# A change to a kernel

A Trainium2 kernel in Tile. Each change is traced through the code before it is run; then its result is given, and at the end why.

## The inputs

From the reference program:

~~~python
kernel_name = 'mk_gnn_resnorm_d1_gnn_r16_4ca5b6'
~~~

The reference program's inputs, by name, type and shape:

~~~text
x: float32 [3125, 768]
src: int32 [53125]
dst: int32 [53125]
edge_type_3: int32 [53125]
L0_gnn_W1: float32 [3, 768, 768]
L0_gnn_q1: float32 [768, 4]
L0_gnn_k1: float32 [768, 4]
L0_gnn_b1: float32 [768]
L0_gnn_W2: float32 [3, 768, 768]
L0_gnn_q2: float32 [768, 1]
L0_gnn_k2: float32 [768, 1]
L0_gnn_b2: float32 [768]
~~~

## The kernel

This version passes the check below. Parts that the changes do not touch are left out, as marked.

~~~python
from bisect import bisect_right
from contextlib import ExitStack
import concourse.bass as bass
import concourse.tile as tile
from concourse import mybir
from concourse._compat import with_exitstack
from concourse.masks import make_identity
F32 = mybir.dt.float32
F32R = mybir.dt.float32r
F16 = mybir.dt.float16
BF = mybir.dt.bfloat16
I32 = mybir.dt.int32
AF = mybir.ActivationFunctionType
ALU = mybir.AluOpType
AX = mybir.AxisListType
# ... lines 16 to 18 left out
P = 128
NEG_SLOPE = 0.2
EPS = 1e-16
LN_EPS = 1e-5
BIG = float(2**100)
NOWHERE = 1 << 13
REACH = 64
assert 2 * REACH == P
GRP = 8
class Counted:
    def __init__(self, engine):
        self.engine, self.cycles, self.done = engine, 0, []
    def add(self, i, to, moving):
        n = 1
        for k in to.shape[1:]:
            n *= k
        if moving.dtype == F32:
            n *= 4
            if to.shape[0] <= 32:
                n //= 4
        self.cycles += max(n, 64)
        self.done.append((self.cycles, i.ins.name))
        return i
    def matmul(self, to, weights, moving, **more):
        return self.add(self.engine.matmul(to, weights, moving, **more), to, moving)
    def transpose(self, to, a, unit):
        return self.add(self.engine.transpose(to, a, unit), to, a)
    def before(self, cycles):
        i = bisect_right(self.done, (cycles, "~"))
        return self.done[i - 1][1] if i else None
def _index(ap):
    return bass.IndirectOffsetOnAxis(ap=ap, axis=0)
SL = 17
CAP = SL * P
# ... lines 53 to 60 stand in the diff
CUT = 8
STEPS2 = {"first": (8.4, 9, 9.05, 11.3, 11.35, 17.4),
          "second": (16.35, 17.5, 17.55, 19.8, 19.85, 25.9),
          "f": (-4, 5),
          "marks": 3,
          "h": (26.1, 26.45, 28.4, 28.5, 34.52, 34.6, 34.62),
          "d": ((37, 38.5, 16), (43.2, 45.2, 20), (45.5, 47, 16), (51.7, 53.7, 20)),
          "second0": (13.3, 13.35, 13.4, 13.5, 13.6, 13.65),
# ... lines 69 to 75 left out
STEPS3 = {"f": -13,
          "marks": -5,
# ... lines 78 to 97 left out
):
# ... lines 99 to 105 left out
    HALF = D // 2
    l1, l2 = layers
    H1 = l1["H"]
    F1 = D // H1
    EP = 125
    ET = E // EP
    assert EP * ET == E and D % P == 0 and H1 == 4 and l2["H"] == 1 and R == 3
    RW = D + 4
    HW = RW // 2
    EARLY = 6
    GB = NB - 4
    NX = 14
    CW = F1 + 1
    LL = FRONT + E + BACK
    NK = (NB - 1) * SL + SLF
    V, S, G, T = nc.vector, nc.scalar, nc.gpsimd, Counted(nc.tensor)
    OOB = float(1 << 20)
    dram = ctx.enter_context(tc.tile_pool(name="fdram", bufs=1, space=DRAM))
    keep = ctx.enter_context(tc.tile_pool(name="keep", bufs=1))
# ... lines 125 to 134 left out
    row = keep.tile([P, P], F32, name="frow")
    G.iota(row, pattern=[[1, P]], base=0, channel_multiplier=0, allow_small_or_imprecise_dtypes=True)
    col = keep.tile([P, 1], F32, name="fcol")
    G.iota(col, pattern=[[0, 1]], base=0, channel_multiplier=1, allow_small_or_imprecise_dtypes=True)
    rel3 = keep.tile([P, R, 3], F32, name="rel3")
    for r in range(R):
        V.memset(rel3[:, r, :], float(r))
    starts = keep.tile([1, 3, 32], I32, name="starts")
# ... lines 143 to 148 left out
    V.tensor_copy(cols[:, 0:1], col)
    bad = keep.tile([1, 2], F32, name="bad")
    oidx = keep.tile([P, 1], I32, name="oidx")
    flag = keep.tile([1, 1], I32, name="flag")
    ridx = keep.tile([P, NB, SL], I32, name="ridx")
    rfirst = keep.tile([P, len(first_rows), SL], I32, name="rfirst")
    dl = keep.tile([P, NB, SL], F32, name="fdl")
# ... lines 156 to 160 left out
    PIECES1 = [(0, i * HW, HW) for i in range(4)] + [(1, 0, HW), (1, HW, WB - HW)]
    PIECES2 = [(i * HW, min(HW, 2 * (D + R) - i * HW)) for i in range(4)]
# ... lines 163 to 171 left out
    class Buffers:
        def __init__(self, more):
            w = [("W", i) for i in range(R * DT)]
            self.waiting = w[:DT] + [("x", b) for b in range(2)]
            for m in range(DT // 2, R * DT // 2):
                self.waiting += w[2 * m:2 * m + 2] + [("T", 2 * m), ("T", 2 * m + 1)]
            self.waiting.append(("x", 2))
# ... lines 179 to 184 left out
        def free(self, *key):
            self.spare.append(self.at.pop(key))
            self.go()
        def go(self):
            while self.waiting and (self.spare or self.waiting[0][0] == "x"):
                kind, i = key = self.waiting.pop(0)
                if kind == "x" and i < 2:
                    x_load(i, share[6 + 2 * i])
                    continue
                if kind == "x":
# ... lines 195 to 199 left out
                    continue
# ... lines 201 to 207 left out
    def x_load(b, row):
        xs[b] = row[:, :D]
# ... lines 210 to 215 left out
    def prepare(work, pools, wide, half):
        def tile_(dt):
            return work.tile([EP, ET], dt, name="e", bufs=6)
        di, si, ti = tile_(I32), tile_(I32), tile_(I32)
# ... lines 220 to 235 left out
        V.tensor_scalar(dB, di, BIG, None, op0=ALU.mult)
# ... lines 237 to 247 left out
        V.scalar_tensor_tensor(rx, si, float(R), ti, op0=ALU.mult, op1=ALU.add)
# ... lines 249 to 294 left out
    def weights_kq(buf, work, psum, kqr, kqs, split, piece, rows_out, more):
# ... lines 296 to 302 left out
        def turn(m):
# ... lines 304 to 322 left out
            for c in (range(2) if m != 2 else (1, 0)):
                i = 2 * m + c
                hi, lo = (w[:, :, :F1] for w in heads(t + c, r))
                own = buf["W", i].rearrange("p (h f) -> p h f", h=H1)
# ... lines 327 to 382 left out
    def base(b):
        return SLF + (b - 1) * SL if b else 0
    def slots(b):
        return SL if b else SLF
# ... lines 387 to 463 left out
        to, n = ((D, 4), (RW + D, 2))[c]
# ... lines 465 to 484 left out
        to = tab1[b * P * R:(b + 1) * P * R, :].rearrange("(p r) f -> p r f", r=R)
# ... lines 486 to 500 left out
    def phase1(pre, work, psum, left, due, more):
        st = a_st
# ... lines 503 to 526 left out
        def c_next(b):
# ... lines 528 to 530 left out
            lim = work.tile([P, 1], F32, name="lim", bufs=2)
            V.tensor_scalar(lim, n, float(P), float(N), op0=ALU.add, op1=ALU.min)
            V.tensor_scalar(m, nx, 1.0 / BIG, lim, op0=ALU.mult, op1=ALU.min)
            own = work.tile([P, 1], F32, name="own", bufs=2)
# ... lines 535 to 544 left out
            low = work.tile([P, 1], I32, name="low", bufs=2)
# ... lines 546 to 548 left out
        def a_last():
# ... lines 550 to 553 left out
            V.tensor_single_scalar(more[:, 1:2], n_all[0:1, NB - 2:NB - 1], float(N - P), op=ALU.is_gt)
# ... lines 555 to 564 left out
        def a_q(b):
            s = st[b]
            a = 0
            for t in s["parts"]:
                n = min(t.shape[-1], CAP - a)
                V.tensor_scalar(t[:, :n], t[:, :n], cols[:, b:b + 1], None, op0=ALU.is_equal)
                a += n
        def a_oh(b):
            s = st[b]
            s["oh"] = work.tile([P, SL, R * 3], F32, name="oh", bufs=2)
            V.tensor_tensor(s["oh"], rel[:, b, :, None].to_broadcast([P, SL, R * 3]),
                            rel3.rearrange("p r s -> p (r s)")[:, None, :].to_broadcast([P, SL, R * 3]),
                            op=ALU.is_equal)
        def a_q2(b):
            s = st[b]
# ... lines 580 to 582 left out
            for j in range(SL):
                T.matmul(pq[:, j // hs, (j % hs) * nq:(j % hs + 1) * nq], s["sT"][j],
                         s["q"], start=True, stop=True)
            s["pq"] = pq
        def a_q3(b):
            s = st[b]
# ... lines 589 to 592 left out
            for c in range(2):
                n = min(hs, SL - c * hs)
                V.tensor_tensor(tq[:, c * hs:c * hs + n],
                                pq[:, c, :n * nq].rearrange("p (j h k) -> p j h k", j=n, h=H1),
                                s["oh"][:, c * hs:c * hs + n, None, :].to_broadcast([P, n, H1, R * 3]), op=ALU.mult)
            V.tensor_reduce(pall[:, b], tq, AX.X, ALU.add)
# ... lines 599 to 617 left out
        def w_load(i):
            if i == 0:
                for s, name in ((0, "k"), (1, "q")):
                    nc.sync.dma_start(kq2[:, s, :], l2[name].rearrange("f h -> h f").to_broadcast([P, D]))
            r, t = divmod(i, DT)
# ... lines 623 to 625 left out
        def w_split(i):
            w = w2.pop(i)
            r, t = divmod(i, DT)
# ... lines 629 to 632 left out
            for s in range(2):
                j = work.tile([P, D], BF, name="w2j", bufs=1)
                V.scalar_tensor_tensor(j, w, 1.0, kq2[:, s, :], op0=ALU.mult, op1=ALU.mult,
# ... lines 636 to 644 left out
        def when(n, f, *a):
            ev.setdefault(n, []).append((f, a))
# ... lines 647 to 677 left out
        for p, (r, f, n) in enumerate(((0, 0, HW), (0, HW, D - HW), (1, 0, HW), (1, HW, D - HW))):
# ... lines 679 to 681 left out
        for n in range(2, max(max(ev), 6 * NB) + 1):
# ... lines 683 to 687 left out
            while len(due) > (n < 6 * NB - EARLY - 1):
                d_row(outs[len(outs_used) % len(outs)], work, *due.pop(0))
                outs_used.append(0)
    def w2_rows():
        return extra.rearrange("p n f -> p (n f)")[:, :DT * D].rearrange("p (t f) -> p t f", t=DT)
    def w2_load(i):
        t, p = divmod(64 * i, P)
        nc.sync.dma_start(w2_rows()[p:p + 64, t], l2["W"][WHOLE, 64 * i:64 * i + 64, :])
    def phase2(work, psum):
        bias1 = work.tile([P, F1], F32, name="fbias1", bufs=1)
        def bias_load():
            for h in range(H1):
                nc.sync.dma_start(bias1[32 * h:32 * h + 32],
                                  l1["b"][None, h * F1:(h + 1) * F1].to_broadcast([32, F1]))
# ... lines 702 to 712 left out
        st = {}
        blk = {}
        landed = {}
        def row_at(k):
            t, i = ring[k % len(ring)]
            return t[:, i, :]
        def gather(k):
            b, j = slot(k)
            i = gather_rows(row_at(k), tab1, b, j)
            paced(i, 2, b, j, -5.5)
# ... lines 723 to 731 stand in the diff
            nc.sync.dma_start(f[:H1 * (e - a)], at(ed_d, 3, a * P - REACH - 1, [[P, e - a], [0, H1], [1, W3 + 1]],
                                                   start(b, regs)))
        def alpha(b, u):
            if u == 0:
                st["a", b] = work.tile([P, SL, H1], F32, name="a", bufs=2)
            a = st["a", b]
            i, e = (0, CUT + 1) if u == 0 else (CUT + 1, slots(b))
            for i_, e_, g in stretches(ring, lambda j: base(b) + j, i, e):
                key = g.rearrange("p n (h f) -> p n h f", h=H1)[:, :, :, F1]
                V.tensor_add(a[:, i_:e_], pall[:, b, i_:e_], key)
                V.memset(key, 1.0)
            V.scalar_tensor_tensor(als[b % 2][:, 1 + i:1 + e], a[:, i:e], NEG_SLOPE, a[:, i:e], op0=ALU.mult, op1=ALU.max)
            al, to = als[b % 2], near[b % 2]
            n = max(i, 1)
            V.tensor_copy(to[:REACH, n - 1:e - 1], al[:REACH, 1 + n:1 + e])
            n = min(e, SL - 1)
            V.tensor_copy(to[P - REACH:, 1 + i:1 + n], al[P - REACH:, 1 + i:1 + n])
# ... lines 749 to 755 stand in the diff
            a, e_ = part(b, u)
            n = H1 * (e_ - a)
            pa, f = st["pa", b, u], st.pop(("f", b, u))[:n]
            F = work.tile([H1 * (SL - CUT), W3], F32, name="F", bufs=1)[:n]
            V.tensor_tensor_scan(F, f[:, 0:W3], pa[:n, P - REACH:2 * P + REACH], -3e38, op0=ALU.add, op1=ALU.max)
            B = work.tile([H1 * (SL - CUT), P + REACH], F32, name="B", bufs=1)[:n]
            V.tensor_tensor_scan(B[:, ::-1], f[:, REACH + 1:W3 + 1][:, ::-1], F[:, REACH:][:, ::-1], -3e38,
                                 op0=ALU.add, op1=ALU.max)
            e = st["e", b, u] = work.tile([H1 * (SL - CUT), P], F32, name="e", bufs=2)[:n]
            V.tensor_sub(e, pa[:n, P:2 * P], B[:, :P])
            S.activation(e, e, AF.Exp)
        def back(b, u):
            e = st.pop(("e", b, u))
# ... lines 769 to 820 stand in the diff
        to2, part2 = (pall[:, c * 7:(c + 1) * 7].rearrange("p b j h -> p (b j h)")[:, :NB * SL].rearrange(
            "p (b j) -> p b j", b=NB) for c in range(2))
        def moves():
            V.tensor_scalar(first_row, n_all[:, :NB], float(R), None, op0=ALU.mult)
            V.tensor_sub(moved[:, 1:], first_row[:, :NB - 1], first_row[:, 1:])
            V.tensor_single_scalar(moved[:, 1:], moved[:, 1:], float(P * R), op=ALU.add)
            V.tensor_copy(to2, ridx)
        def move(b):
            V.tensor_scalar(part2, ridx, first_row[:, b:b + 1], moved[:, b:b + 1], op0=ALU.is_ge, op1=ALU.mult)
            V.tensor_add(to2, to2, part2)
            if b == NB - 1:
                V.tensor_scalar(rfirst, to2[:, :len(first_rows)], NP * R - 1, None, op0=ALU.min)
        def moved_all():
# ... lines 834 to 849 stand in the diff
            s["ey"] = ey.rearrange("p c (w f) -> p (c w) f", w=2)[:, :, :F1]
            S.activation(s["ey"], s["y"], AF.Exp)
        def busy(n):
            po = banks[0]
            for _ in range(n):
                T.matmul(po[:, :P], ident, ident, start=True, stop=True)
        def turned(s, c):
            if c == 0:
                for t in range(4):
                    T.transpose(s["pt"][:, 0, t * P:(t + 1) * P], s["y"][:, t, :P], ident)
                return
            for t in range(2):
                T.transpose(s["pt"][:, 1, t * P:(t + 1) * P], s["rest"][:, t * P:(t + 1) * P], ident)
# ... lines 863 to 876 left out
        def low_parts(s, c):
# ... lines 878 to 882 left out
            for (to, rest), (high, _) in zip(rests(s, 1), rests(s, 0)):
# ... lines 884 to 908 left out
        def d_products(b):
            s = blk[b]
            hT = s["hT"]
            for p, (f, n) in enumerate(PIECES2):
                po = s["po", p] = banks[p % 2]
                i = 0
                for t in range(DT):
                    for k, w in ((0, 0), (0, 1), (1, 0)):
                        T.matmul(po[:, :n], hT[:, k, t, :], weights[0][w][:, t, f:f + n], start=(i == 0),
# ... lines 918 to 925 left out
        def d_row(b, p):
            s = blk[b]
            po = s["po", p]
            r, c = divmod(p, 2)
            n = HW if c == 0 else D + 1 - HW
            S.copy(rows[r][:, c * HW:c * HW + n], po[:, :n])
            if b == NB - 1:
                f = slice(c * HW, (c + 1) * HW)
# ... lines 934 to 936 left out
        def d_tail(b, p):
            s = blk[b]
            po = s.pop(("po", p))
            n = D + 1 - HW
            if p == 1:
                t = tails[b % 2]
                V.tensor_copy(t[:, 0:1], po[:, n:n + 1])
                V.tensor_copy(q2f[:, b, 0:2], po[:, n + 1:n + 3])
                nc.sync.dma_start(s["rows"][:, WHOLE, D:], t)
            if p == 3:
                V.tensor_copy(q2f[:, b, 2:3], po[:, n:n + 1])
# ... lines 948 to 953 stand in the diff
        late = 15
        when(base(late), moves)
        for i in range(NB - 1):
            when(base(late) + STEPS2["move"] + i * (NB - 1 - late) * SL / (NB - 2), move, i + 1)
        when(NK + 1, moved_all)
        for b in range(NB):
            at_0 = base(b + 1) - SL
            when(max(at_0 + STEPS2["marks"], 0.5), marks, b)
            for u, name in enumerate(("first", "second")):
                when(max(at_0 + STEPS2["f"][u], 0.1 + 0.1 * u), f_load, b, u)
                for d, f in zip(STEPS2[name], (alpha, turn, scan, back, weigh, sums)):
                    if b > 0:
                        when(at_0 + d, f, b, u)
                if b == 0:
                    for d, f in zip(STEPS2["second0" if u else name], (alpha, turn, scan, back, weigh, sums)):
                        if u == 1 or f is not sums:
                            when(d, f, b, u)
                    if u == 0:
                        for i, d in enumerate(STEPS2["sums0"]):
                            when(d, sums, b, u, i)
# ... lines 974 to 976 left out
            for i, (a, e, m) in enumerate(STEPS2["d"]):
# ... lines 978 to 984 left out
            assert n == 72
        ev += [(k, -1, gather, (k,)) for k in range(NK)]
        ev += [(NK + 12, len(ev) + b, x_load3, (b,)) for b in range(len(xbs))]
        for i in range(D // 64):
            when(base(NB - 1) + STEPS2["w2"] + 0.3 * i, w2_load, i)
        for k, _, f, a in sorted(ev, key=lambda e: e[:2]):
# ... lines 991 to 993 left out
    def phase3(work, psum):
# ... lines 995 to 1004 left out
        blk = {b: {} for b in range(NB)}
        st = {}
# ... lines 1007 to 1010 left out
        def places(b):
            w = [list(x) for x in NARROW[:slots(b)]]
            w[-1] += range(w[-1][-1] + 1, 8)
            return [(j, x[0]) for j, x in enumerate(w)] + [(j, t) for j, x in enumerate(w) for t in x[1:]]
        def runs(b):
            o = places(b)
            a = 0
            while a < len(o):
                e, (j, t) = a, o[a]
                while e < len(o) and o[e] == (j + e - a, t):
# ... lines 1021 to 1023 left out
        def turns(b):
            o = [[x for x in sorted(places(b)) if x[1] // 2 == t] for t in range(4)]
            return [[x[i] for x in o if i < len(x)] for i in range(max(map(len, o)))]
        def row_at(k):
            t, i = ring[k % len(ring)]
            return t[:, i, :]
        near = work.tile([P, NB, SL], F32, name="near", bufs=1)
        V.tensor_single_scalar(near, dl, 255.0, op=ALU.min)
        whole = work.tile([P, 2, NB, SL], F32, name="whole", bufs=1)
        V.tensor_scalar(whole[:, 0], rel, float(WHOLE), 256.0, op0=ALU.is_equal, op1=ALU.mult)
        V.tensor_scalar(whole[:, 1], whole[:, 0], -1.0, 256.0, op0=ALU.mult, op1=ALU.add)
        for u in range(2):
            V.tensor_add(whole[:, u], whole[:, u], near)
        n_places = max(len(places(b)) for b in range(2))
        code = work.tile([P, NB, n_places], F32, name="code", bufs=1)
        for g, b in ((slice(0, 1), 0), (slice(1, NB), 1)):
            for a, e, j, t in runs(b):
                V.tensor_single_scalar(code[:, g, a:e], whole[:, t % 2, g, j:j + e - a], -16.0 * t, op=ALU.add)
        wide = [min(x[0], 6) for x in NARROW]
        asked = work.tile([P, NB, SL], F32, name="asked", bufs=1)
        V.scalar_tensor_tensor(asked, rel, 256.0, near, op0=ALU.mult, op1=ALU.add)
# ... lines 1045 to 1049 left out
        for r in range(R):
            V.tensor_single_scalar(node[:, r], row[:, :span], 256.0 * r, op=ALU.add)
# ... lines 1052 to 1055 left out
        for k in range(2):
            V.tensor_single_scalar(wanted[:, 16 * k:16 * k + 16], row[:, :16], 256.0 * k, op=ALU.add)
        half = work.tile([P, 2], F32, name="half", bufs=1)
        hi = work.tile([P, 1], I32, name="hi", bufs=1)
        V.tensor_copy(hi, col)
        V.tensor_single_scalar(hi, hi, 16, op=ALU.bitwise_and)
        V.tensor_single_scalar(half[:, 1:2], hi, 0.0, op=ALU.is_gt)
        V.tensor_single_scalar(half[:, 0:1], hi, 0.0, op=ALU.is_equal)
# ... lines 1064 to 1069 left out
        def gather(k):
            b, j = slot(k)
            i = gather_rows(row_at(k), tab2, b, j)
            paced(i, 3, b, j, 4, j % 4 == 1)
            landed[b, j] = i.ins.name
        def f_load(b):
            s = blk[b]
            s["f"] = exbuf.tile([H1 * (SL - CUT), W3 + 1], F32, name="f", bufs=2)[:SL]
# ... lines 1078 to 1083 left out
        def a_q2(b):
            s = blk[b]
            pq = s["pq"] = bank
            T.matmul(pq[:, :R * P], one, s["qd"].rearrange("p r n -> p (r n)"), start=True, stop=True)
        def a_q3(b, a, e):
# ... lines 1089 to 1092 left out
            for j in range(a, e):
# ... lines 1094 to 1096 left out
                V.scalar_tensor_tensor(junk, node[:, :, :n], asked[:, b, j:j + 1], q[:, :, n0:n0 + n],
                                       op0=ALU.is_equal, op1=ALU.mult, accum_out=s["qe"][:, j:j + 1])
        def a_alpha(b):
            s = blk[b]
            a = work.tile([P, SL], F32, name="a", bufs=2)
            for i, e, g in stretches(ring, lambda j: base(b) + j, 0, slots(b)):
                V.tensor_add(a[:, i:e], s["qe"][:, i:e], g[:, :, D])
            if slots(b) < SL:
                V.tensor_copy(a[:, slots(b):], s["qe"][:, slots(b):])
            al = als[b % 2]
            V.scalar_tensor_tensor(al[:, 1:SL + 1], a, NEG_SLOPE, a, op0=ALU.mult, op1=ALU.max)
            V.tensor_copy(next_to[b % 2][:REACH, :SL - 1], al[:REACH, 2:SL + 1])
            V.tensor_copy(next_to[b % 2][P - REACH:, 1:], al[P - REACH:, 1:SL])
        def a_turn(b):
            pa = blk[b]["pa"] = psum.tile([P, 512], F32, name="pa", bufs=1)
            T.transpose(pa[:SL, P:2 * P], als[b % 2][:, 1:SL + 1], ident)
            T.transpose(sides(pa[:SL]), next_to[b % 2], ident)
        def a_scan(b):
            s = blk[b]
            pa, f = s["pa"], s["f"]
            F = work.tile([SL, W3], F32, name="F", bufs=1)
            V.tensor_tensor_scan(F, f[:, 0:W3], pa[:SL, P - REACH:2 * P + REACH], -3e38, op0=ALU.add, op1=ALU.max)
# ... lines 1119 to 1122 left out
            V.tensor_sub(s["e"], pa[:SL, P:2 * P], B[:, :P])
# ... lines 1124 to 1126 left out
        def a_back(b):
            s = blk[b]
            T.transpose(s["pa"][:, 3 * P:3 * P + SL], s["e"], ident[:SL, :SL])
        def marks(b):
            n = len(places(b))
            o = blk[b]["marks"] = work.tile([P, 32, 32], F32, name="marks", bufs=2)
            V.tensor_tensor(o[:, :n], wanted[:, None, :].to_broadcast([P, n, 32]),
                            code[:, b, :n, None].to_broadcast([P, n, 32]), op=ALU.is_equal)
        def weigh(b):
            o = blk[b]["marks"]
            p = blk[b]["pa"][:, 3 * P:3 * P + SL]
            at_ = places(b)
            a = 0
            while a < len(at_):
                e, j = a, at_[a][0]
                while e < len(at_) and at_[e][0] == j + e - a:
                    e += 1
                u = o[:, a:e]
                V.tensor_tensor(u, u, p[:, j:j + e - a, None].to_broadcast([P, e - a, 32]), op=ALU.mult)
                a = e
        def sums(b, i):
            s = blk[b]
            if i == 0:
                s["acc"] = [psum.tile([P, 2, 512], F32, name=f"acc{u}", bufs=1) for u in range(2)]
            at_ = places(b)
            for o in turns(b)[i:i + 1]:
                for c in range(2):
                    for j, w in o:
                        u = w % 2
                        t = w // 2
                        own = [x for x in sorted(at_) if x[1] == w]
                        m = T.matmul(s["acc"][u][32 * t:32 * t + 32, c, :HALF + 2 * c], s["marks"][:, at_.index((j, w)), :],
                                     row_at(base(b) + j)[:, c * HALF:][:, :HALF + 2 * c], start=((j, w) == own[0]),
                                     stop=((j, w) == own[-1]))
                        tc.declare_no_dep(m.ins, landed[b, j], reason="the scores of this slot wait for its rows")
        def r_own(b, c):
# ... lines 1163 to 1165 left out
            S.activation(s["A"][:, c], s["acc"][0][:, c, :HALF], AF.Identity, scale=half[:, 1:2])
        def r_other(b, c):
            s = blk[b]
            V.scalar_tensor_tensor(s["A"][:, c], s["acc"][1][:, c, :HALF], half[:, 0:1], s["A"][:, c],
                                   op0=ALU.mult, op1=ALU.add)
        def r_zc(b):
            s = blk[b]
            s["z"] = work.tile([P, 2], F32, name="z", bufs=2)
            for u in range(2):
                V.tensor_copy(s["z"][:, u:u + 1], s["acc"][u][:, 1, HALF + 1:HALF + 2])
        def r_z(b):
            s = blk[b]
            for u in range(2):
                T.matmul(bank[:, 384:385], both[u], s["z"][:, u:u + 1], start=(u == 0), stop=(u == 1))
        def r_z2(b):
            s = blk[b]
            z = s["zz"] = work.tile([P, 2], F32, name="zz", bufs=2)
            V.tensor_scalar(z[:, 0:1], bank[:, 384:385], EPS, None, op0=ALU.add)
            V.scalar_tensor_tensor(z[:, 1:2], z[:, 0:1], LN_EPS, z[:, 0:1], op0=ALU.mult, op1=ALU.mult)
# ... lines 1185 to 1187 left out
        def r_plus(b, u):
            y = blk[b]["y"].rearrange("p (c f) -> p c f", c=2)
            V.scalar_tensor_tensor(y, blk[b]["acc"][u][:, :, :HALF], half[:, u:u + 1], y, op0=ALU.mult, op1=ALU.add)
        done = [row_at(k)[:, :D].bitcast(F32R) for k in range(NK - 2 * SL, NK - SL)]
# ... lines 1192 to 1198 left out
        def r_turn(b, c):
            s = blk[b]
            for t in range(3):
                T.transpose(dense[c][:, t * P:(t + 1) * P], s["A"][:, c, t * P:(t + 1) * P], ident)
        def halves(a):
            return a.rearrange("p (a s i) -> p a s i", s=2, i=16)
        def r_high(b, c):
# ... lines 1206 to 1208 left out
            f = slice(c * HALF, (c + 1) * HALF)
            S.copy(halves(s["AT"][:, f]), halves(dense[c][:, :HALF])[:, :, ::-1, :])
        def r_low(b, c):
            f = slice(c * HALF, (c + 1) * HALF)
# ... lines 1213 to 1219 left out
        def d_products(b):
            s = blk[b]
            for to, (f, n) in zip(dense, cuts):
                if split(b):
                    for i, (a, w) in enumerate(((ATs[0], w2h), (ATs[1], w2h), (ATs[0], w2l))):
                        for t in range(DT):
                            T.matmul(to[:, :n], a[:, t * P:(t + 1) * P], w[t][:, f:f + n], start=(i + t == 0),
                                     stop=(i == 2 and t == DT - 1))
                            yield
                    continue
                for t in range(DT):
                    T.matmul(to[:, :n], s["AT"][:, t * P:(t + 1) * P], w2[:, t, f:f + n], start=(t == 0),
                             stop=(t == DT - 1))
                    yield
# ... lines 1234 to 1242 stand in the diff
            V.tensor_tensor(v[0], dl, lim[:, 0, None, :].to_broadcast([P, NB, SL]), op=ALU.is_ge)
            V.tensor_tensor(v[1], dl, lim[:, 1, None, :].to_broadcast([P, NB, SL]), op=ALU.is_lt)
            V.tensor_mul(v[0], v[0], v[1])
            V.tensor_tensor(v[1], dl, own[:, :, None].to_broadcast([P, NB, SL]), op=ALU.is_lt)
            V.tensor_tensor(v[1], v[1], v[0], op=ALU.is_gt)
            out_ = work.tile([P, 1], F32, name="outside", bufs=1)
            V.tensor_reduce(out_, v[1].rearrange("p b j -> p (b j)"), AX.X, ALU.add)
            return out_
        def windows2(out_):
            T.matmul(bank[:1, 384:385], out_, rel3[:, 1, 0:1], start=True, stop=True)
# ... lines 1253 to 1276 left out
        def e_low(b):
# ... lines 1278 to 1280 left out
            s["low"] = work.tile([P, 1], F32, name="low", bufs=2)
            V.scalar_tensor_tensor(s["low"], s["mv"][:, 0:1], -1.0, sd, op0=ALU.mult, op1=ALU.mult)
        def e_out(b):
            s = blk[b]
            y = s["y"]
            if b < NB - 1:
                S.activation(y, y, AF.Identity, bias=s["low"], scale=s["sd"])
            else:
                S.activation(y[:, :HALF], y[:, :HALF], AF.Identity, bias=s["low"], scale=s["sd"])
                V.tensor_scalar(y[:, HALF:], y[:, HALF:], s["sd"], s["low"], op0=ALU.mult, op1=ALU.add)
# ... lines 1291 to 1300 left out
            stored.append(i.ins)
        ev = []
        def when(k, f, *a):
            ev.append((k, len(ev), f, a))
        for b in range(NB):
            e = base(b) + slots(b)
            t = STEPS3
            for i, (k, f, m) in enumerate(zip(t["q"], (a_q, a_q2, a_q3, a_q3), ((), (), (0, 9), (9, SL)))):
                when(max(e + k, 0.05 + 0.05 * i + 1.5 * b), f, b, *m)
            when(max(e + t["f"], 0.2 + 1.5 * b), f_load, b)
            when(max(e + t["marks"], 0.5 + 1.5 * b), marks, b)
            for k, f in zip(t["s"], (a_alpha, a_turn, a_scan, a_exp, a_back, weigh)):
                when(e + k, f, b)
            for i in range(8):
                when(e + t["s"][6] + i * t["round"], sums, b, i)
# ... lines 1316 to 1329 left out
            assert n == 2 * DT * each
# ... lines 1331 to 1338 left out
        ev.append((0.9, -1, lambda: windows2(windows()), ()))
        for k, _, f, a in sorted(ev, key=lambda e: e[:2]):
            f(*a)
    with tc.manual_schedule():
        with tc.tile_pool(name="share", bufs=1) as pool:
# ... lines 1344 to 1348 left out
            with tc.tile_pool(name="wbuf", bufs=1) as wbuf:
                weights[0] = [wbuf.tile([P, DT, WA], F32R, name=f"wa{s}") for s in "HL"]
                with tc.tile_pool(name="wrest", bufs=1) as wrest, tc.tile_pool(name="pre", bufs=1) as pre:
                    weights[1] = [wrest.tile([P, DT, WB], F32R, name=f"wb{s}") for s in "HL"]
                    due = []
                    last = [GB, GB + 2, GB + 3, GB + 1]
                    left = d_products([(b, p) for r in range(R) for b in range(2) for p in (2 * r, 2 * r + 1)]
                                      + [(b, p) for b in range(2, GB) for p in range(6)]
                                      + [(b, p) for p in range(6) for b in last], due)
                    for i in range(2):
                        edge_rows.append(pre.tile([64, P], F32, name=f"T{i}"))
# ... lines 1360 to 1362 left out
                    def more(n):
                        for _ in range(n):
# ... lines 1365 to 1367 left out
                    ) as psum:
# ... lines 1369 to 1375 left out
                        outs = [share[i][:, c * HW:(c + 1) * HW] for i in (6, 8) for c in range(2)]
                        shown = []
                        def rows_out(n):
                            while len(due) > n:
                                d_row(outs[len(shown) % 4], work, *due.pop(0))
                                shown.append(0)
# ... lines 1382 to 1387 left out
                    ) as psum:
                        pools.append(psum)
# ... lines 1390 to 1411 left out
):
# ... lines 1413 to 1419 left out
    HALF = D // 2
    EP = 125
    ET = E // EP
    assert EP * ET == E and D % P == 0
    NS = (E + NB * P) // P + 1
# ... lines 1425 to 1428 left out
    const = ctx.enter_context(tc.tile_pool(name="const", bufs=1))
# ... lines 1430 to 1434 left out
    row = const.tile([P, P], F32, name="row")
    nc.gpsimd.iota(row, pattern=[[1, P]], base=0, channel_multiplier=0,
                   allow_small_or_imprecise_dtypes=True)
    col = const.tile([P, 1], F32, name="col")
    nc.gpsimd.iota(col, pattern=[[0, 1]], base=0, channel_multiplier=1,
                   allow_small_or_imprecise_dtypes=True)
    rec = const.tile([P, NS, 4], I32, name="rec")
    dl = const.tile([P, NS], F32, name="dl")
    first = const.tile([P, NS], F32, name="first")
# ... lines 1444 to 1446 left out
    def load_weights(ly):
        H = ly["H"]
# ... lines 1449 to 1459 left out
    def attention_weights(ly, w, kq, work, psum):
        H = ly["H"]
# ... lines 1462 to 1474 left out
    def table_rows(ly, work):
        H = ly["H"]
# ... lines 1477 to 1481 left out
    def dense(ly, block, w, rows, tab, qtab, work, psum, before=None):
        H = ly["H"]
        F = D // H
        CW = HALF + H
        RW = D + 2 * H
# ... lines 1487 to 1534 left out
        blk = prep.tile([EP, ET], I32, name="blk")
        nc.vector.tensor_single_scalar(blk, dsti, 7, op=ALU.logical_shift_right)
# ... lines 1537 to 1559 left out
    def place_edges(prep, psum, erec, oh, s, cnt, below, ones):
# ... lines 1561 to 1572 left out
        base = prep.tile([EP, NB], F32, name="base")
# ... lines 1574 to 1585 left out
        to = prep.tile([EP, ET], I32, name="to")
        nc.vector.scalar_tensor_tensor(to, lo, float(NS), hi, op0=ALU.mult, op1=ALU.add)
# ... lines 1588 to 1600 left out
        last = prep.tile([P, NS], F32, name="last")
# ... lines 1602 to 1611 left out
        nc.vector.scalar_tensor_tensor(last, sb, float(P), last, op0=ALU.mult, op1=ALU.add)
        nc.vector.tensor_scalar(dest, last, col, None, op0=ALU.add)
        return scattered
    def read_slots(prep, psum, scattered):
        i = nc.gpsimd.dma_start(rec, rec_d.rearrange("(p k) c -> p k c", k=NS))
        whole = mybir.DependencyInfo(mybir.DependencyClass.Sync, mybir.DependencyReason.DATA)
        for j in scattered:
            tc.add_manual_dep(i.ins, j.name, whole, reason="every record is in place")
# ... lines 1620 to 1630 left out
    def edges(ly, tab, qtab, agg, work, psum):
        H = ly["H"]
        F = D // H
        RW = D + 2 * H
        AW = D + H if H > 1 else RW
        m_old = work.tile([P, H], F32, name="m", bufs=6)
        nc.vector.memset(m_old, 0.0)
        acc = work.tile([P, AW], F32, name="acc", bufs=5)
        nc.vector.memset(acc, 0.0)
        state = {"m": m_old, "acc": acc}
        st = {}
        def load(k):
            if k % GRP == 0:
                st["drow"] = work.tile([P, GRP, P], BF, name="drow", bufs=3)
# ... lines 1645 to 1650 left out
        def scores(k):
# ... lines 1652 to 1659 left out
            sel = work.tile([P, P], F32, name="sel", bufs=7)
            nc.vector.tensor_scalar(sel, row, dl[:, k:k + 1], None, op0=ALU.is_equal)
            s.update(al=al, sT=sT, pen=pen, sel=sel)
        def by_node(k):
            s = st[k]
            pa = psum.tile([P, H, P], F32, name="pa", bufs=2)
# ... lines 1666 to 1668 left out
            nc.tensor.matmul(pa, ident16, s["pen"][:, None, :].to_broadcast([P, H, P]), start=False, stop=True,
                             skip_group_check=True)
# ... lines 1671 to 1674 left out
            nc.vector.tensor_reduce(tm, s["pa"], AX.X, ALU.max)
# ... lines 1676 to 1699 left out
        def sums(k):
            s = st[k]
            po = psum.tile([P, 2, 512], F32, name="po", bufs=2)
            if H == 1:
                c = RW // 2
                for i in range(2):
                    nc.tensor.matmul(po[:, i, :c], s["sw"][:, 0, :], s["g"][:, i * c:(i + 1) * c],
                                     start=True, stop=True)
            else:
                c = F + 1
                for h in range(H):
                    j = h % 2
                    nc.tensor.matmul(po[:, h // 2, j * c:(j + 1) * c], s["sw"][:, h, :],
                                     s["g"][:, h * c:(h + 1) * c], start=(j == 0), stop=(j == 1),
                                     skip_group_check=True)
            s.update(po=po)
        def gather_up(k):
            s = st[k]
            acc = work.tile([P, AW], F32, name="acc", bufs=5)
# ... lines 1719 to 1744 left out
    def per_node(ly, n, a, plus, work):
        H = ly["H"]
        F = D // H
        rz = work.tile([P, H], F32, name="rz", bufs=3)
# ... lines 1749 to 1762 left out
    def tables(n, ly):
        RW = D + 2 * ly["H"]
        AW = D + ly["H"] if ly["H"] > 1 else RW
# ... lines 1766 to 1770 left out
    with tc.tile_pool(name="prep", bufs=1) as prep, tc.tile_pool(name="dwork", bufs=2) as work, tc.tile_pool(
# ... lines 1772 to 1788 left out
    with tc.tile_pool(name="ework", bufs=2) as work, tc.tile_pool(name="epsum", bufs=2, space=PSUM) as psum:
        w2, kq2 = load_weights(l2)
        edges(l1, tab1, qtab1, agg1, work, psum)
    with tc.tile_pool(name="dwork2", bufs=2) as work, tc.tile_pool(name="dpsum2", bufs=2, space=PSUM) as psum:
        bias1 = spread_bias(l1, work)
        def h_block(b):
# ... lines 1795 to 1798 left out
            low = work.tile([P, D], F32, name="low", bufs=2)
# ... lines 1800 to 1809 left out
    with tc.tile_pool(name="ework2", bufs=2) as work, tc.tile_pool(name="epsum2", bufs=2, space=PSUM) as psum:
        edges(l2, tab2, qtab2, agg2, work, psum)
    with tc.tile_pool(name="fwork", bufs=3) as work:
        bias2 = spread_bias(l2, work)
        for b in range(NB):
# ... lines 1815 to 1830 left out
            low = work.tile([P, 1], F32, name="low")
# ... lines 1832 to 1869 left out
~~~

## The check

Each version is built for the chip and then run in the instruction-level simulator with its race detector on. The run must end, and the outputs must be finite and agree with the reference within bounds. A version can fail by a data race, a semaphore race, a deadlock, NaN or inf, wrong values, a read of memory that it has not written, or a refusal by the build. The simulator fills memory that was never written with NaN and refuses most reads of bytes that still belong to an earlier tile. Tile gives a tile its slot at its first write; tiles of one tag take their slots in the order in which the code first writes them, while other ready work may be reordered; a deadlock over slots is found when the kernel is built.

## Change 1, to the kernel above

~~~diff
--- before.py
+++ after.py
@@ -53,8 +53,8 @@
 SLF = 14
 FRONT = 256
 BACK = CAP + P + 256
-WINDOW = ((0,), (0,), (0,), (0, 1), (0, 1), (1,), (1,), (1,), (1, 2), (1, 2), (2,), (2,), (2, 3), (2, 3), (3,), (3,),
-          (3,))
+REGIONS = ((0, 3), (19, 3), (41, 3), (63, 3), (82, 2), (96, 3))
+REGION = tuple(k for k, (_, n) in enumerate(REGIONS) for _ in range(n))
 NARROW = ((0,), (0, 1), (0, 1), (1, 2), (1, 2), (2,), (2, 3), (3,), (3, 4), (3, 4), (4, 5), (4, 5), (5, 6), (5, 6),
           (6, 7), (6, 7), (7,))
 WHOLE = 2
@@ -723,9 +723,28 @@
             landed[b, j] = i.ins.name
         def part(b, u):
             return (0, CUT) if u == 0 else (CUT, slots(b))
-        def places(b, u):
-            r = range(*part(b, u))
-            return [(j, WINDOW[j][0]) for j in r] + [(j, WINDOW[j][1]) for j in r if len(WINDOW[j]) > 1]
+        slot_node = work.tile([P, SL, 32], F32, name="slot_node", bufs=1)
+        share_of = work.tile([P, 4, len(REGIONS)], F32, name="share_of", bufs=1)
+        pairs = []
+        def constants():
+            low = work.tile([P, 1], I32, name="low5", bufs=1)
+            V.tensor_copy(low, col)
+            V.tensor_single_scalar(low, low, 31, op=ALU.bitwise_and)
+            V.memset(share_of, 0.0)
+            for k, (first, n) in enumerate(REGIONS):
+                w, c = divmod(first, 32)
+                j = REGION.index(k)
+                for t, (f, e) in enumerate(((c, 32), (0, c))):
+                    if f == e:
+                        continue
+                    V.tensor_copy(slot_node[:, j:j + n, f:e],
+                                  row[:, None, 32 * (w + t) + f:32 * (w + t) + e].to_broadcast([P, n, e - f]))
+                    pairs.append((w + t, k))
+                    if c == 0:
+                        V.memset(share_of[:, w, k:k + 1], 1.0)
+                    else:
+                        V.tensor_single_scalar(share_of[:, w + t, k:k + 1], low, float(c),
+                                               op=ALU.is_lt if t else ALU.is_ge)
         def f_load(b, u):
             a, e = part(b, u)
             f = st["f", b, u] = exbuf.tile([H1 * (SL - CUT), W3 + 1], F32, name="f", bufs=2)
@@ -749,7 +768,7 @@
         def turn(b, u):
             a, e = part(b, u)
             n = H1 * (e - a)
-            pa = st["pa", b, u] = psum.tile([P, 512], F32, name=f"pa{u}", bufs=1)
+            pa = st["pa", b, u] = psum.tile([P, 512], F32, name="pa", bufs=1)
             T.transpose(pa[:n, P:2 * P], als[b % 2][:, 1 + a:1 + e].rearrange("p j h -> p (j h)"), ident)
             T.transpose(sides(pa[:n]), near[b % 2][:, a:e].rearrange("p j h -> p (j h)"), ident)
         def scan(b, u):
@@ -769,52 +788,31 @@
             n = e.shape[0]
             T.transpose(st["pa", b, u][:, 3 * P:3 * P + n], e, ident[:n, :n])
         def marks(b):
-            o = st["marks", b] = work.tile([P, 24, 32], F32, name="marks", bufs=1)
-            n = 0
-            for u in range(2):
-                at_ = places(b, u)
-                i = 0
-                while i < len(at_):
-                    e, (j, t) = i, at_[i]
-                    while e < len(at_) and at_[e] == (j + e - i, t):
-                        e += 1
-                    V.tensor_tensor(o[:, n + i:n + e, :], row[:, None, 32 * t:32 * t + 32].to_broadcast([P, e - i, 32]),
-                                    dl[:, b, j:j + e - i, None].to_broadcast([P, e - i, 32]), op=ALU.is_equal)
-                    i = e
-                n += len(at_)
+            n = slots(b)
+            o = st["marks", b] = work.tile([P, SL, 32], F32, name="marks", bufs=1)
+            V.tensor_tensor(o[:, :n], slot_node[:, :n], dl[:, b, :n, None].to_broadcast([P, n, 32]), op=ALU.is_equal)
         def weigh(b, u):
-            a, e_ = part(b, u)
-            n = H1 * (e_ - a)
-            sel = st["sel", b, u] = work.tile([P, 13, H1, 32], F32, name="sel", bufs=2)
+            a, e = part(b, u)
+            n = H1 * (e - a)
+            sel = st["sel", b, u] = work.tile([P, SL - CUT, H1, 32], F32, name="sel", bufs=2)
             p = st.pop(("pa", b, u))[:, 3 * P:3 * P + n].rearrange("p (j h) -> p j h", h=H1)
-            at_ = places(b, u)
-            off = u * len(places(b, 0))
-            i = 0
-            while i < len(at_):
-                e, j = i, at_[i][0]
-                while e < len(at_) and at_[e][0] == j + e - i:
-                    e += 1
-                V.tensor_tensor(sel[:, i:e], st["marks", b][:, off + i:off + e, None, :].to_broadcast([P, e - i, H1, 32]),
-                                p[:, j - a:j - a + e - i, :, None].to_broadcast([P, e - i, H1, 32]), op=ALU.mult)
-                i = e
-        def sums(b, u, part=None):
-            if u == 0 and part != 1:
-                blk[b] = {"acc": [None, None]}
+            V.tensor_tensor(sel[:, :e - a], st["marks", b][:, a:e, None, :].to_broadcast([P, e - a, H1, 32]),
+                            p[:, :, :, None].to_broadcast([P, e - a, H1, 32]), op=ALU.mult)
+        def sums(b, u, half=None):
+            if u == 0 and half != 1:
+                blk[b] = {"acc": psum.tile([P, (len(REGIONS) + 1) // 2, 512], F32, name="acc", bufs=1)}
             acc = blk[b]["acc"]
-            every = sorted(places(b, 0)) + sorted(places(b, 1))
-            mine = places(b, u)
+            a, e = part(b, u)
             sel = st["sel", b, u]
-            n = (len(mine) + 1) // 2
-            for j, t in sorted(mine)[{None: slice(None), 0: slice(n), 1: slice(n, None)}[part]]:
-                c = t // 2
-                own = [x for x in every if x[1] // 2 == c]
-                if (j, t) == own[0]:
-                    acc[c] = psum.tile([P, 512], F32, name=f"acc{c}", bufs=1)
-                last = [x for x in every if x[1] == t][-1]
+            n = a + (e - a + 1) // 2
+            for j in range(n if half == 1 else a, n if half == 0 else e):
+                k = REGION[j]
+                c, o = divmod(k, 2)
                 for h in range(H1):
-                    i_ = T.matmul(acc[c][32 * h:32 * h + 32, t % 2 * CW:(t % 2 + 1) * CW], sel[:, mine.index((j, t)), h, :],
-                                  row_at(base(b) + j)[:, h * CW:(h + 1) * CW], start=((j, t) == own[0]),
-                                  stop=((j, t) == last), skip_group_check=True)
+                    i_ = T.matmul(acc[32 * h:32 * h + 32, c, o * CW:(o + 1) * CW], sel[:, j - a, h, :],
+                                  row_at(base(b) + j)[:, h * CW:(h + 1) * CW],
+                                  start=(j == 0 or REGION[j - 1] // 2 != c),
+                                  stop=(j == slots(b) - 1 or REGION[j + 1] != k), skip_group_check=True)
                     tc.declare_no_dep(i_.ins, landed[b, j], reason="the ones of this slot wait for its rows")
         first_row = work.tile([P, NB], F32, name="first_row", bufs=1)
         moved = work.tile([P, NB], F32, name="moved", bufs=1)
@@ -834,16 +832,32 @@
             V.tensor_copy(ridx, to2)
         def e_y(b):
             s = blk[b]
-            acc = [a[:, :HW].rearrange("p (w f) -> p w f", w=2) for a in s["acc"]]
-            rz = work.tile([P, 2, 2], F32, name="rz", bufs=2)
-            for c in range(2):
-                V.tensor_scalar(rz[:, c], acc[c][:, :, F1], EPS, None, op0=ALU.add)
+            acc = s["acc"][:, :, :HW].rearrange("p c (o f) -> p c o f", o=2)
+            k_ = REGION[slots(b) - 1] + 1
+            zs = work.tile([P, 4, len(REGIONS)], F32, name="zs", bufs=2)
+            z = work.tile([P, len(REGIONS)], F32, name="z", bufs=2)
+            rz = work.tile([P, 4], F32, name="rz", bufs=2)
+            if k_ < len(REGIONS):
+                V.memset(z, 0.0)
+            for o in range(2):
+                V.tensor_copy(z[:, o:k_:2], acc[:, :(k_ - o + 1) // 2, o, F1])
+            V.tensor_tensor(zs, share_of, z[:, None, :].to_broadcast([P, 4, len(REGIONS)]), op=ALU.mult)
+            V.tensor_reduce(rz, zs, AX.X, ALU.add)
+            V.tensor_scalar(rz, rz, EPS, None, op0=ALU.add)
             V.reciprocal(rz, rz)
+            V.tensor_tensor(zs, share_of, rz[:, :, None].to_broadcast([P, 4, len(REGIONS)]), op=ALU.mult)
             y = s["y"] = work.tile([P, 4, F1], F32, name="y", bufs=1)
             s["rest"] = work.tile([P, 2 * P], F32, name="rest", bufs=1)
-            for w in range(4):
-                V.scalar_tensor_tensor(y[:, w], acc[w // 2][:, w % 2, :F1], rz[:, w // 2, w % 2:w % 2 + 1],
-                                       bias1, op0=ALU.mult, op1=ALU.add)
+            begun = set()
+            for w, k in pairs:
+                if k >= k_:
+                    if w not in begun:
+                        V.tensor_copy(y[:, w], bias1)
+                        begun.add(w)
+                    continue
+                V.scalar_tensor_tensor(y[:, w], acc[:, k // 2, k % 2, :F1], zs[:, w, k:k + 1],
+                                       y[:, w] if w in begun else bias1, op0=ALU.mult, op1=ALU.add)
+                begun.add(w)
         def e_x(b):
             s = blk[b]
             ey = psum.tile([P, 2, 512], F32, name="pt", bufs=1)
@@ -948,6 +962,7 @@
         ev = []
         def when(k, f, *a):
             ev.append((k, len(ev), f, a))
+        when(3, constants)
         when(10, bias_load)
         for k, n in STEPS2["busy"]:
             when(k, busy, n)
@@ -1234,9 +1249,9 @@
         def windows():
             lim = work.tile([P, 2, SL], F32, name="lim", bufs=1)
             for j in range(SL):
-                assert {w // 2 for w in NARROW[j]} <= set(WINDOW[j])
-                V.memset(lim[:, 0, j:j + 1], 16.0 * NARROW[j][0])
-                V.memset(lim[:, 1, j:j + 1], 16.0 * NARROW[j][-1] + 16.0)
+                first = REGIONS[REGION[j]][0]
+                V.memset(lim[:, 0, j:j + 1], float(max(first, 16 * NARROW[j][0])))
+                V.memset(lim[:, 1, j:j + 1], float(min(first + 32, 16 * NARROW[j][-1] + 16)))
             own = work.tile([P, NB], F32, name="own3", bufs=1)
             V.tensor_sub(own, n_all[:, 1:NB + 1], n_all[:, :NB])
             v = [work.tile([P, NB, SL], BF, name=f"v{i}", bufs=1) for i in range(2)]
~~~

### Trace

1. The hunks, in order.
 - Constants: `WINDOW` is replaced by `REGIONS` and `REGION`.
 - `places(b, u)` goes. New SBUF tiles `slot_node` [P, SL, 32] and `share_of` [P, 4, 6] appear, with a list `pairs` and a function `constants()` that fills all three.
 - `turn`: PSUM tags `pa0`, `pa1` become one tag `pa`, bufs=1.
 - `marks`, `weigh`, `sums`: `marks` shrinks to [P, SL, 32] and reads `slot_node`; `sel` shrinks to 9 slots; `acc` becomes one three-bank tile.
 - `e_y`: new tiles `zs`, `z`, `rz`; it reads `share_of`, `pairs` and `acc`.
 - Events: `when(3, constants)` is added.
 - `windows` in phase 3: new limits from `REGIONS`.

2. Region table. The counts 3+3+3+3+2+3 give 17 = `SL`, so `REGION` is 0,0,0,1,1,1,2,2,2,3,3,3,4,4,5,5,5. Every slot has an entry. For first=19, `divmod` gives w=0, c=19: columns 19..31 take nodes 19..31 and columns 0..18 take nodes 32..50. For first=96, c=0: the second piece has f == e == 0 and is skipped. Each column therefore holds the node with the same residue mod 32, and every column of slots 0..16 is filled once `constants` has run.

3. `share_of` is zeroed, then given `low >= c` for the first window and `low < c` for the second. For region 1, window 0 gets lanes 19..31 and window 1 lanes 0..18, which agrees with step 2. `low` is an int32 tile taken from `col` and masked with 31, the same form as `hi` in phase 3. The operands are SBUF tiles starting at partition 0. The values close.

4. PSUM space. Visible before: `pa0`, `pa1`, `acc0`, `acc1` at one bank each and `pt` at two. After: `pa` one, `acc` three, `pt` two. Both totals are six, so the visible bank count is unchanged.

5. One `pa` slot for both halves. For b > 0, the first half turns at +9 and its last reader `weigh` is at +11.35. The second half turns at +17.5 and is weighed at +19.85. The next block's first turn is at +26. For b = 0, the first half spans 9 to 11.35 and the second 13.35 to 13.6 by `second0`. The traced lives do not overlap, so the slot is released each time before its next owner is written.

6. Accumulation in `acc`. Bank c holds regions 2c and 2c+1, in columns `o*CW`. `start` is true at j=0, 6 and 12, where `REGION[j - 1] // 2 != c`. At j=3 it is false: region 1's columns have clear bits and the first matmul overwrites them. This is the idiom the Trainium skill's PSUM page allows: `first_mm` only on the first group in a bank × quadrant, with the others on disjoint columns. Each head has its own quadrant 32h. Two times CW fits in 512 columns for the `[:, :HW]` view read by `e_y`. This closes.

7. Block 0 has slots(0) = `SLF` = 14, and `REGION[13]` = 4, so k_=5. Region 5 is never written for that block. `z` is zeroed first; o=0 copies three entries into `z[:, 0:5:2]` and o=1 copies two into `z[:, 1:5:2]`. Pair (3,5) is skipped because k >= k_. No unwritten column of `acc` is read.

8. `sel` has `SL - CUT` = 9 slots. The halves use 8 slots, then 9 (6 in block 0), and `sel[:, j - a]` stays inside. SBUF growth from `slot_node` is 17*32*4 = 2176 bytes, while two `sel` buffers shrink by 4*4*32*4 = 2048 bytes each and `marks` by 896 bytes. The visible sum shrinks.

9. Who writes `slot_node` before its first read? Its only writer is `constants`, queued by `when(3, constants)`. Its reader is `marks`, in `V.tensor_tensor(o[:, :n], slot_node[:, :n], ...)`. `marks` is queued by `when(max(at_0 + STEPS2["marks"], 0.5), marks, b)` with `at_0 = base(b + 1) - SL`.
 - For b=0: base(1) = `SLF + (1 - 1) * SL` = 14, so at_0 = 14 - 17 = -3.
 - `"marks": 3` gives -3 + 3 = 0, and the max with 0.5 gives 0.5.
 - For b=1: base(2) = 31, at_0 = 14, so `marks` is at 17.
 - The loop is `for k, _, f, a in sorted(ev, key=lambda e: e[:2])`, so key 0.5 precedes key 3.
 `marks(0)` is emitted before `constants()`.

10. Can anything put the write first? `when` only appends; being first in the list settles ties in k alone, and 0.5 against 3 is not a tie. No printed line outside `constants` writes `slot_node`. Dependencies follow traced order, so the later writes of `slot_node` cannot be a producer for the earlier read; they become writes that must wait for it. The region also stands under `tc.manual_schedule()`. The old `marks` read `row`, filled by `G.iota` at the top, so 0.5 was harmless there. Now columns 0..31 of slots 0..13 are read while the tile has had no write at all and hence no slot from a write. The bytes were either never written or belong to an earlier tile.

11. Do the other readers have the same problem? `share_of` and `pairs` are first used in `e_y(0)`. The printed first sums of block 0 come from `second0` at 13.65, and `e_y` needs them, so it lies well after 3. The `marks` calls of later blocks also follow 3. Only `marks(0)` is early.

12. `windows`: the lower limit is max(first, 16*NARROW[j][0]) and the upper min(first+32, 16*NARROW[j][-1]+16). For j=3: max(19, 16) = 19 and min(51, 48) = 48, a proper intersection. For j=16: max(96, 112) = 112 and min(128, 128) = 128. It is consistent with both layouts.

13. Weighing. The geometry, accumulation flags and bank lives close. The one fault is the order of `constants` at 3 and `marks(0)` at 0.5, which is certain on every schedule since it is fixed by sorting. It is met early in phase 2, before any value from block 0 reaches an output. If the read were allowed to go on, NaN node numbers would compare unequal and give wrong values, but the check refuses an unwritten read first. The forecast is a read of memory never written.

Verdict before the run: it reads memory that it has not written, or goes out of bounds (chance of passing: 4 in 100).

### Result

The version read memory that it had not written, or went out of bounds.

~~~text
RuntimeError: Attempt to read data for sbuf tensor slot_node_6230 (id: 567) accessed memory that's potentially conflicting with
  - e_706 (line 218, id: 72)
  - e_840 (line 218, id: 81)
~~~

## Trying a fix

Step 9 found it: `marks(0)` sorts at 0.5, before its only writer `constants` at 3. Hence `slot_node` has no write when read, and its bytes still conflict with `e_706` and `e_840`. The repair must sort `constants` below 0.5; moving that added event leaves the marks times alone.

~~~diff
--- before.py
+++ after.py
@@ -963,5 +963,5 @@
         def when(k, f, *a):
             ev.append((k, len(ev), f, a))
-        when(3, constants)
+        when(0.3, constants)
         when(10, bias_load)
         for k, n in STEPS2["busy"]:
~~~

At 0.3, `constants` is emitted before `marks(0)` at 0.5, so the read gets a producer and the first write of `slot_node` waits for the old tiles on its bytes. `row` and `col` are filled long before. No tile size or bank count changes. The remaining risk is a fault that the early stop hid, in the merged `pa`, the three-bank `acc` or the weighted sums of `e_y`; the traced geometry and lives make that less likely. Chance of passing: 83 in 100.

The patched version passed the check.

The run confirms that writing `slot_node` ahead of `marks(0)` removes the refused read; the patched version was not run on a chip. The patch cures the fault, since the comparison now has its constants. It gives up nothing of the change but the later place of `constants`. The "must" in the plan of the fix is too strict: by the printed keys, raising the clamp 0.5 in the `marks` event above 3 would also put the write first, as block 0 first weighs at 11.35; that was not run.

## Why change 1 failed

The stated check decides: Tile places a tile at its first write, and most reads of bytes that still belong to an earlier tile are refused. The former `marks` also ran at 0.5, but it read `row`, filled by `G.iota` at the top, so the early key was safe. On a chip (not run), the comparison would be emitted ahead of the constants, so block 0 would take its marks from stale bytes: the code settles that the results would be harmed.

The trace in hindsight. The forecast was right, and by the right cause; the patched version moves one key and passes. Step 9 decided it. Step 10 left two cases open, "never written or belong to an earlier tile"; the message shows the second for some of the bytes. Step 13's "a read of memory never written" holds for the tile, but some of the bytes had belonged to earlier tiles, so for those its side remark "NaN node numbers" has no support. Recounted and right: bytes 2176, 2048 and 896 in step 8; six visible banks in step 4; turns and weighs in step 5; `k_` = 5 in step 7; limits 19, 48, 112, 128 in step 12. Step 4 covers visible tags only, and step 11 rests partly on left-out lines: the keys of `e_y` and of block 0's first-half sums (`STEPS2["sums0"]`) are not printed, and 13.65 is the key of its second-half sums. Step 1 errs on one tile: `rz` is not new, since the old `e_y` already had it as [P, 2, 2]; nothing rests on that. No second fault was named, and the run showed none.

To carry over. When a change moves an operand from a tile filled at the top to one filled by a scheduled event, compute the sort key of that event and of its earliest reader, including the clamped first-block key.
